# A change to a kernel

A Trainium2 kernel in Tile. Each change is traced through the code before it is run; then its result is given, and at the end why.

## The inputs

From the reference program:

~~~python
kernel_name = 'mk_sandwich_d2_jaxref_r4_773f9b'
~~~

The reference program's inputs, by name, type and shape:

~~~text
L0_attn_hidden_states: float32 [4, 512, 512]
L0_attn_in_proj_w: float32 [1024, 512]
L0_attn_gate_proj_w: float32 [1024, 512]
L0_attn_out_proj_w: float32 [512, 1024]
L0_attn_conv_weight: float32 [1024, 4]
L0_attn_conv_bias: float32 [1024]
L0_attn_dt_w: float32 [16, 64]
L0_attn_dt_b: float32 [16]
L0_attn_A_log: float32 [16, 64]
L0_attn_B: float32 [16, 64]
L0_attn_C: float32 [16, 64]
L0_attn_D: float32 [16, 64]
L0_ffn_gate_weight: float32 [8, 512]
L0_ffn_gate_up_weights: float32 [8, 704, 512]
L0_ffn_down_weights: float32 [8, 512, 352]
L0_ffn_shared_gate_up: float32 [1408, 512]
L0_ffn_shared_down: float32 [512, 704]
L1_attn_Wq: float32 [512, 2048]
L1_attn_Wk: float32 [512, 2048]
L1_attn_Wv: float32 [512, 2048]
L1_attn_Wa: float32 [512, 16]
L1_attn_ba: float32 [16]
L1_attn_Wb: float32 [512, 16]
L1_attn_bb: float32 [16]
L1_attn_Wg: float32 [512, 2048]
L1_attn_Wo: float32 [2048, 512]
L1_attn_qcw: float32 [2048, 4]
L1_attn_qcb: float32 [2048]
L1_attn_kcw: float32 [2048, 4]
L1_attn_kcb: float32 [2048]
L1_attn_vcw: float32 [2048, 4]
L1_attn_vcb: float32 [2048]
L1_attn_ln_w: float32 [128]
L1_attn_ln_b: float32 [128]
L1_ffn_switch_w: float32 [8, 262144]
L1_ffn_switch_b: float32 [8]
L1_ffn_w1: float32 [8, 32, 32]
L1_ffn_b1: float32 [8, 32]
L1_ffn_w2: float32 [8, 32, 32]
L1_ffn_b2: float32 [8, 32]
L1_ffn_w3: float32 [512, 512]
L1_ffn_b3: float32 [512]
~~~

## The kernel

This version passes the check below. Parts that the changes do not touch are left out, as marked.

~~~python
from contextlib import ExitStack
import numpy as np
import concourse.bass as bass
import concourse.tile as tile
from concourse import mybir
from concourse._compat import with_exitstack
F32 = mybir.dt.float32
I32 = mybir.dt.int32
U32 = mybir.dt.uint32
AF = mybir.ActivationFunctionType
ALU = mybir.AluOpType
AX = mybir.AxisListType
ENGINES = [getattr(mybir.EngineType, n) for n in ("PE", "DVE", "Activation", "Pool", "SP")]
P = 128
B, S, D = 4, 512, 512
NT = B * S // P
TPB = S // P
KD = D // P
EPS = 1e-5
CI, H1 = 1024, 16
NCT = CI // P
E, F, NX = 8, 352, 10
FCH = [(0, 128), (128, 128), (256, 96)]
NG = (2 * B * S + E * (P - 1)) // P
H2, CP = 16, P + 1
NPAIR = H2 // 2
BK, NCG = 32, 4
NM = BK // NCG
NB = P // BK
CHUNKS = [(c, j) for c in range(TPB) for j in range(2)]
UNITS = 2 * TPB
E2, HD = 8, 32
def _constants():
    i = np.arange(P)
    eye = np.eye(P)
    parts = {"ident": eye, "center": eye - 1.0 / P}
    row, col = i[:, None], i[None, :]
    parts["unit"] = np.stack(
        [i[:, None] // BK + NCG * np.arange(NM) == n for n in range(BK)], axis=2
    ).reshape(P, -1)
    dpad = np.zeros((P, TPB, CP))
    dpad[i, :, i + 1] = 1.0
    parts["dpad"] = dpad.reshape(P, -1)
    parts["half"] = i[:, None] // HD % 2 == np.arange(2)
    parts["ones"] = np.ones((P, P))
    parts["key"] = np.broadcast_to(E - np.arange(E), (P, E))
    pad1 = np.zeros((P, TPB, CP))
    pad1[:, :, 0] = 1.0
    parts["pad1"] = pad1.reshape(P, -1)
    at, n = {}, 0
# ... lines 51 to 63 stand in the diff
        self.users, self.tile = [], None
    def __call__(self):
        if self.tile is None:
            self.tile = self.make()
        return self.tile
class Op:
    def __init__(self, engine, us, due, trace, after, slots, landing):
        self.engine, self.us, self.due, self.trace = engine, us, due, trace
# ... lines 72 to 78 stand in the diff
    def slot(self, pool, tag, shape, bufs, free=False):
        late = pool is self.late
        def make():
            return (pool[0] if late else pool).tile(list(shape), F32, tag=tag, name=tag, bufs=bufs)
        slot = Slot(make, tag, late)
        queue = self.tags.setdefault(tag, {"bufs": bufs, "order": [], "live": [], "free": free})
        queue["order"].append(slot)
        return slot
    def op(self, engine, us, due, trace, after=(), slots=(), landing=0.0):
        after = [o for o in after if o]
        if any(slot.late for slot in slots):
            after.append(self.opening)
        op = Op(engine, us, due, trace, after, list(slots), landing)
        for slot in op.slots:
            slot.users.append(op)
        self.ops.append(op)
        return op
    def start(self, op, clock):
        at = max(clock, op.ready)
        taken = {}
        for slot in op.slots:
# ... lines 100 to 121 left out
        first = 0
# ... lines 123 to 162 left out
    def trace(self):
        nc, last = self.tc.nc, {}
        for ins in nc.cur_bb.bb.instructions:
            last[ins.engine] = ins.name
        for op in self.sequence():
            known = len(nc.cur_bb.bb.instructions)
            for slot in op.slots:
                slot()
            op.trace()
            for ins in nc.cur_bb.bb.instructions[known:]:
                if ins.engine not in ENGINES:
                    continue
                if ins.engine in last:
                    self.tc.add_manual_dep(
                        ins,
                        last[ins.engine],
                        mybir.DependencyInfo(
                            mybir.DependencyClass.NoSync, mybir.DependencyReason.DATA
                        ),
                        reason="planned order",
                    )
                last[ins.engine] = ins.name
@with_exitstack
def network(ctx: ExitStack, tc: tile.TileContext, a: dict, out: bass.AP):
    nc = tc.nc
    glob = ctx.enter_context(tc.tile_pool(name="glob", bufs=1))
    small = ctx.enter_context(tc.tile_pool(name="small", bufs=4))
    psum = ctx.enter_context(tc.tile_pool(name="psum", bufs=1, space=bass.MemoryType.PSUM))
    dram = ctx.enter_context(tc.tile_pool(name="dram", bufs=2, space=bass.MemoryType.DRAM))
    def ps(tag, shape=(P, 512)):
        return psum.tile(list(shape), F32, tag=tag, name=tag, bufs={"mm": 3, "tr": 3, "sq": 2}[tag])
    x_in = a["x"].rearrange("(i p) d -> i p d", p=P)
    early = ctx.enter_context(ExitStack())
    xp = early.enter_context(tc.tile_pool(name="xp", bufs=1))
    x = [xp.tile([P, D], F32, tag=f"x{i}", name=f"x{i}") for i in range(NT)]
    for i in range(TPB):
# ... lines 199 to 206 stand in the diff
    ident, ones = c("ident"), c("ones")
    xg = dram.tile([NG * P, D], F32, tag="xg", name="xg", bufs=1)
    yg = dram.tile([NG * P, D], F32, tag="yg", name="yg", bufs=1)
    xs = [dram.tile([P, D], F32, tag=f"xs{i}", name=f"xs{i}", bufs=1) for i in range(NT)]
    ys = [dram.tile([P, D], F32, tag=f"ys{i}", name=f"ys{i}", bufs=1) for i in range(NT)]
    mhalf = glob.tile([P, 1], F32, tag="mhalf", name="mhalf")
# ... lines 213 to 215 left out
        mv = small.tile([P, n, 2], F32, tag=f"mv{tag}", name="mv")
        for j, src in enumerate(srcs):
            st = small.tile([P, 6], F32, tag="st", name="st")
            nc.vector.bn_stats(st, src)
            nc.vector.bn_aggr(mv[:, j, :], st)
        rs = small.tile([P, n], F32, tag=f"rs{tag}", name="rs")
# ... lines 222 to 229 left out
        tp = ps("tr")
# ... lines 231 to 233 left out
    def norm_transposed(pool, dst, b):
        tiles = [x[b * TPB + i] for i in range(TPB)]
        mv, rs = stats(tiles, EPS, "x")
        for i in range(TPB):
            xn = pool.tile([P, D], F32, tag="xn", name="xn", bufs=2)
            normalise(xn, tiles[i], mv, rs, i)
            transposed(dst, xn, i)
        return mv, rs
    def residual(pool, i, y):
        mv, rs = stats([y], EPS, "r")
        yn = pool.tile([P, D], F32, tag="xn", name="yn", bufs=2)
        normalise(yn, y, mv, rs, 0)
        nc.gpsimd.tensor_tensor(x[i], x[i], yn, ALU.add)
    def project(dst, w, xT, n=KD):
        for k in range(n):
            nc.tensor.matmul(dst, lhsT=w(k), rhs=xT[:, k, :], start=k == 0, stop=k == n - 1)
    def conv_silu(pool, dst, p, w, bias):
        cv = pool.tile([P, S], F32, tag="cv", name="cv", bufs=2)
        nc.scalar.activation(cv, p, AF.Identity, bias=bias, scale=w[:, 3:4])
        for j in range(1, 4):
            nc.vector.scalar_tensor_tensor(
                cv[:, j:], p[:, : S - j], w[:, 3 - j : 4 - j], cv[:, j:], ALU.mult, ALU.add
            )
        sg = pool.tile([P, S], F32, tag="sg", name="sg", bufs=2)
        nc.scalar.activation(sg, cv, AF.Sigmoid)
        nc.gpsimd.tensor_tensor(dst, cv, sg, ALU.mult)
    def top2(pool, logits, g):
        def t(tag, shape):
            return pool.tile(shape, F32, tag=tag, name=tag, bufs=1)
# ... lines 263 to 270 left out
        ri = t("t2r", [P, g])
        nc.vector.tensor_reduce(ri, e, AX.X, ALU.add)
        nc.vector.reciprocal(ri, ri)
        hots, cur = [], e
        for k in range(2):
# ... lines 276 to 282 left out
            hot = t(f"t2h{k}", [P, g, E])
            nc.vector.tensor_tensor(hot, kk, bc(km), ALU.is_equal)
            hots.append(hot)
            if k == 0:
                cur = t("t2c", [P, g, E])
# ... lines 288 to 298 stand in the diff
            for w, name in ((w_in, "w_in"), (w_gate, "w_gate")):
                src = a[name].rearrange("(k p) c -> p k c", p=P)
                for k in range(KD):
                    nc.scalar.dma_start(w[:, k, :], src[:, k, :])
            src = a["w_out"].rearrange("(k p) d -> p k d", p=P)
            for k in range(0, NCT, 2):
# ... lines 305 to 393 stand in the diff
        with (
            tc.tile_pool(name="w2", bufs=2) as wp,
            tc.tile_pool(name="s2", bufs=1) as sp,
            tc.tile_pool(name="e2", bufs=2) as ep,
# ... lines 398 to 425 left out
                        pg, pu = ps("mm"), ps("mm")
# ... lines 427 to 433 left out
                    pd = ps("tr")
# ... lines 435 to 449 left out
                xT = home.tile([P, KD, S], F32, tag="xT", name="xT")
                norms.append(norm_transposed(sp, xT, b))
                lg = ps("sq")[:, : TPB * E]
# ... lines 453 to 474 left out
            def t(tag, shape, dtype=F32):
                return sp.tile(shape, dtype, tag=tag, name=tag)
# ... lines 477 to 481 left out
            inside = ps("sq")[:, : NT * E]
            nc.tensor.matmul(inside, lhsT=before, rhs=flat, start=True, stop=True)
            totals = ps("sq")[:, : NT * E]
# ... lines 485 to 503 left out
            tiles = t("tiles", [P, E])
# ... lines 505 to 533 left out
                gate = glob.tile([P, NT], F32, tag=f"gate{k}", name="gate")
# ... lines 535 to 550 left out
                xn = sp.tile([P, D], F32, tag="xn", name="row", bufs=2)
# ... lines 552 to 571 left out
                p = ps("tr")
# ... lines 573 to 576 left out
                pg, pu = ps("mm")[:, :F], ps("mm")[:, :F]
# ... lines 578 to 588 left out
                p = ps("tr")
# ... lines 590 to 597 left out
                pd = ps("sq")
# ... lines 599 to 614 left out
    def upper_layer(first):
        with (
            tc.tile_pool(name="b3", bufs=1, reuse_waits="tile") as bp,
            tc.tile_pool(name="p3", bufs=1, reuse_waits="tile") as pl,
        ):
# ... lines 620 to 650 left out
            def slot(tag, shape, bufs):
                return plan.slot(pl, tag, shape, bufs)
# ... lines 653 to 658 left out
            def bank(tag):
                return plan.slot(psum, tag, (P, 512), {"mm": 3, "tr": 3, "sq": 2}[tag], free=True)
# ... lines 661 to 664 left out
            def mm(dst, lhsT, rhs, start=True, stop=True):
                nc.tensor.matmul(dst, lhsT=lhsT, rhs=rhs, start=start, stop=stop)
            def rstd(rs, v, eps):
                nc.gpsimd.tensor_scalar(rs, v, eps, None, ALU.add)
                nc.gpsimd.tensor_tensor(rs, rs, mhalf.to_broadcast(list(rs.shape)), ALU.pow)
            def row_stats(src, where, due, after, us=0.7):
                mv, rs = (plan.slot(pl, n, [P, w], 6, free=True) for n, w in (("mv", 2), ("rs", 1)))
                def aggregate():
                    st = small.tile([P, 6], F32, tag="st", name="st")
# ... lines 674 to 680 stand in the diff
                return op(
                    "DVE",
                    us,
                    due,
                    lambda: nc.vector.tensor_scalar(
                        dst(), src(), mv()[:, 0:1], rs(), ALU.subtract, ALU.mult
                    ),
                    [r, *after],
                    [mv, rs, *where],
                )
            def columns(dst, src, i, due, after):
                tp = bank("tr")
                def turn():
                    for k in range(KD):
                        nc.tensor.transpose(one(tp(), k), one(src(), k), ident)
# ... lines 696 to 707 left out
            def shared_last(due):
# ... lines 709 to 712 left out
                def product(p, w, k, rhs, due, after, slots, stop):
                    return op("PE", 0.88, due, lambda: mm(p(), w(), rhs(), k == 0, stop), after, slots)
# ... lines 715 to 777 left out
                def renew():
                    first["close"]()
                    plan.late.append(
                        ctx.enter_context(
                            tc.tile_pool(name="l3", bufs=1, side="right", reuse_waits="tile")
# ... lines 783 to 785 left out
            def begin(b, due):
                xT = plan.slot(pl, "xT3", [P, KD, S], 3, free=True)
                turned, stored[b] = [], []
                for i in range(TPB):
# ... lines 790 to 820 left out
                    ad = op(
# ... lines 822 to 824 left out
                        lambda xr=xr, yr=yr: nc.gpsimd.tensor_tensor(xr(), xr(), yr(), ALU.add),
# ... lines 826 to 904 left out
                def keep():
                    nc.sync.dma_start(dd()[0], al().rearrange("h c t -> h (c t)"))
                    nc.sync.dma_start(dd()[1], ga())
                kept = op("SP", 0.2, due, keep, [sc], [al, ga, dd], landing=3.0)
                return {"xT": xT, "turned": turned, "dd": dd, "kept": kept, "nb": nb, "scaled": scaled}
# ... lines 910 to 916 stand in the diff
                for k in range(KD):
                    ops.append(
                        op(
                            "PE",
# ... lines 921 to 930 left out
            def prepare(seq, h, blocks, due):
# ... lines 932 to 954 left out
                    [m, seq["nb"]],
                )
# ... lines 957 to 963 stand in the diff
                        (1, qk, lambda: qk()[:, 0, :]),
                        (0, qk, lambda: qk()[:, 1, :]),
                        (2, vT, lambda: vT()),
                    )
                ):
                    d = due + 0.1 * n
                    w, cv, sg = slot("wh", [P, KD * P], 5), slot("cv", [P, S], 2), slot("sg", [P, S], 2)
# ... lines 971 to 974 left out
                    last = op(
# ... lines 976 to 982 left out
                        [p, cv],
                    )
# ... lines 985 to 991 stand in the diff
                                p()[:, : S - t],
                                cw[:, j, h, 3 - t : 4 - t],
                                cv()[:, t:],
# ... lines 995 to 1020 left out
                for half in range(2):
# ... lines 1022 to 1052 left out
                    masked.append(op("DVE", 0.7, due + 0.2, mask, [*pe, sc], [p, lp, m]))
                def give():
                    for n in range(NB):
                        at = q[n]
# ... lines 1057 to 1063 stand in the diff
                hd["kq"] = []
                for j in range(2):
                    hd["kq"].append(
# ... lines 1067 to 1089 left out
                def turn():
                    for cc in range(TPB - 1):
                        nc.tensor.transpose(one(tp(), cc), one(qk()[:, 0, :], cc), ident)
# ... lines 1093 to 1108 left out
            def solve(pair, heads, blocks, yi, free, due):
                lb, xb = slot("lb", [P, BK, BK], 1), slot("xb", [P, NM, BK], 1)
                def take():
                    flat = blocks().rearrange("j c n i t -> (j c n) (i t)")
                    for g in range(NCG):
                        nc.sync.dma_start(
# ... lines 1115 to 1121 stand in the diff
                    0.45,
                    due,
                    lambda: nc.gpsimd.tensor_copy(
                        xb(), c("unit").rearrange("p (m t) -> p m t", m=NM)
# ... lines 1126 to 1129 left out
                for i in range(BK - 1):
# ... lines 1131 to 1145 left out
                    d = due + 0.4 * i / BK
                    last = op("DVE", us, d, multiply, [last, ld], [lb, xb, term])
                    last = op("DVE", us, d, add, [last], [xb, term])
                solved = kept_slot("solved", [BK, NM, NCG, BK])
# ... lines 1150 to 1161 stand in the diff
                    return lps[u // TPB]()[at, u % TPB, 0, cols]
                def view(p, w):
                    return p()[:, : UNITS * w].rearrange("p (u c) -> p u c", c=w)
                turned = []
# ... lines 1166 to 1179 left out
                copies = {0: ("DVE", nc.vector.tensor_copy), 2: ("ACT", nc.scalar.copy)}
# ... lines 1181 to 1200 left out
                ps = {0: bank("tr"), 2: bank("tr")}
                def other(ps=ps):
                    for u in range(UNITS):
                        for n, p in ps.items():
# ... lines 1205 to 1211 stand in the diff
                        due + 0.05,
                        lambda n=n: yi[q[n], :, q[n + 1]],
                        lambda n=n, p=p: view(p, BK)[q[n]],
# ... lines 1215 to 1246 left out
            def recur(heads, yi, inverse, due):
# ... lines 1248 to 1250 left out
                for cc in range(TPB):
# ... lines 1252 to 1258 left out
                    for j, hd in enumerate(heads):
                        vT, lp, kq, gc, kt = hd["tiles"]
                        def error(j=j, p=p, vT=vT, kq=kq, st=st, cc=cc):
                            mm(half(p, j), one(vT(), cc), c("center"), True, not st)
                            if st:
                                mm(half(p, j), kq()[:, 0, cc - 1, :], st()[:, j, :], False, True)
# ... lines 1265 to 1271 stand in the diff
                                [p, r, vT, kq, *([st] if st else [])],
                            )
                        )
# ... lines 1275 to 1301 left out
                                mm(half(p, j), hd["tiles"][4]()[:, cc, :], u()[:, j, :])
# ... lines 1303 to 1308 left out
                            [p, u, st, *(hd["tiles"][4] for hd in heads)],
# ... lines 1310 to 1318 left out
                                        hd["tiles"][3]()[:, cc : cc + 1],
# ... lines 1320 to 1329 left out
                            [p, st, *([old] if old else []), *(hd["tiles"][3] for hd in heads)],
# ... lines 1331 to 1334 left out
                        vT, lp, kq, gc, kt = hd["tiles"]
# ... lines 1336 to 1357 left out
                    for j in range(2):
                        squares = lateslot("squares", [P, P], 1)
                        at = 2 * cc + j
# ... lines 1361 to 1367 stand in the diff
                                    o[cc]()[:, j, :],
                                    AF.Square,
                                    accum_out=ss()[:, at : at + 1],
# ... lines 1371 to 1375 left out
                return o, ss, outs, used
            def finish(seq, pair, o, ss, outs, y, due):
                rs = lateslot("rso", [P, UNITS], 2)
# ... lines 1379 to 1385 stand in the diff
                    h = 2 * pair + j
                    wg, wo = lateslot("wg", [P, KD * P], 2), lateslot("wo", [P, D], 2)
# ... lines 1388 to 1407 left out
                for j in range(2):
# ... lines 1409 to 1426 left out
                    def turn(p=p, j=j):
                        for cc in range(TPB):
                            nc.tensor.transpose(one(p(), cc), o[cc]()[:, j, :], ident)
# ... lines 1430 to 1441 left out
                    gated.append(
                        (
                            oT,
                            op(
# ... lines 1446 to 1448 left out
                                lambda oT=oT, gt=gt: nc.gpsimd.tensor_tensor(
# ... lines 1450 to 1496 left out
            def route(b, y, sums, due):
# ... lines 1498 to 1562 left out
                def t(tag, shape):
                    return lateslot(tag, shape, 1)
# ... lines 1565 to 1579 left out
                def choose():
# ... lines 1581 to 1584 left out
                    for k in range(2):
# ... lines 1586 to 1590 left out
                        if k == 0:
# ... lines 1592 to 1594 left out
                            now = cur()
                    nc.vector.tensor_tensor(
                        tmp(), hot(), ex().unsqueeze(1).to_broadcast([P, 2, E2]), ALU.mult
# ... lines 1598 to 1604 stand in the diff
                        pick(),
                        w12[:, 0].unsqueeze(1).to_broadcast([P, 2, HD, E2]),
                        hot().unsqueeze(2).to_broadcast([P, 2, HD, E2]),
# ... lines 1608 to 1660 left out
            def experts_of(b, r, due):
# ... lines 1662 to 1722 left out
                for i in range(TPB):
# ... lines 1724 to 1748 left out
                    ad = op(
# ... lines 1750 to 1752 left out
                        lambda xf=xf, yn=yn: nc.gpsimd.tensor_tensor(xf(), xf(), yn(), ALU.add),
# ... lines 1754 to 1790 left out
            plan.trace()
    state_space()
    upper_layer(experts())
def _by_channel(v, n):
# ... lines 1795 to 1801 stand in the diff
    dtw = t["L0_attn_dt_w"].reshape(CI)
# ... lines 1803 to 1810 stand in the diff
    for j in range(2):
        gu[j, :, :F] = shared[:, j * F : (j + 1) * F]
# ... lines 1813 to 1830 left out
    k2[:, P + E * NT : P + E * NT + NT] = np.arange(NT) * P
    k2[:, P + E * NT + NT :] = np.arange(NG)
    w12 = np.stack([t["L1_ffn_w1"].transpose(2, 1, 0), t["L1_ffn_w2"].transpose(2, 1, 0)], axis=1)
    b12 = np.stack([t["L1_ffn_b1"].T, t["L1_ffn_b2"].T], axis=1)
# ... lines 1835 to 1841 stand in the diff
        "w_out": t["L0_attn_out_proj_w"].T,
        "wr": _by_channel(t["L0_ffn_gate_weight"].T, KD),
# ... lines 1844 to 1872 left out
~~~

## The check

Each version is built for the chip and then run in the instruction-level simulator with its race detector on. The run must end, and the outputs must be finite and agree with the reference within bounds. A version can fail by a data race, a semaphore race, a deadlock, NaN or inf, wrong values, a read of memory that it has not written, or a refusal by the build. The simulator fills memory that was never written with NaN and refuses most reads of bytes that still belong to an earlier tile. Tile gives a tile its slot at its first write; tiles of one tag take their slots in the order in which the code first writes them, while other ready work may be reordered; a deadlock over slots is found when the kernel is built. The race detector takes semaphore waits and drains, with what follows from them, as order. Queue order serves between TensorE's matmuls and transposes, except in the row-tile case below; on another engine it does not order a compute instruction's write after an earlier compute instruction's read, whatever the distance. It also counts as data races, when nothing orders them, two engines on one PSUM bank and 32-partition quadrant, reads included; two matmuls from different row tiles of one tiling mode into one bank and quadrant; and two Pool instructions in which different Q7 cores both read or both write the same 16 partitions, the cores being counted from each operand's start partition. A wait on an engine's compute instruction covers its earlier compute instructions. Most reads of SBUF or PSUM bytes last written under another tensor's name are refused, padding included.

## Change 1, to the kernel above

~~~diff
--- before.py
+++ after.py
@@ -51,13 +51,9 @@
     for name, a in parts.items():
         at[name] = (n, n + a.shape[1])
         n += a.shape[1]
-    sel = np.zeros((H1, NCT, P))
-    for ct in range(NCT):
-        for half in range(2):
-            sel[2 * ct + half, ct, half * 64 : (half + 1) * 64] = 1.0
     packed = np.concatenate([np.asarray(a, np.float32) for a in parts.values()], axis=1)
-    return packed, at, sel.reshape(H1, -1).astype(np.float32)
-CONST, AT, SEL = _constants()
+    return packed, at
+CONST, AT = _constants()
 class Slot:
     def __init__(self, make, tag, late):
         self.make, self.tag, self.late = make, tag, late
@@ -72,7 +68,7 @@
         self.after, self.slots, self.landing = after, slots, landing
         self.then, self.missing, self.ready = [], 0, 0.0
 class Plan:
-    CROSS, DRAIN, AHEAD = 0.2, 0.2, 2.5
+    CROSS, DRAIN, AHEAD = 0.1, 0.2, 2.5
     def __init__(self, tc):
         self.tc, self.ops, self.tags = tc, [], {}
         self.late, self.opening = [], None
@@ -199,8 +195,6 @@
         nc.sync.dma_start(x[i], x_in[i])
     const = glob.tile([P, CONST.shape[1]], F32, tag="const", name="const")
     nc.scalar.dma_start(const, a["const"])
-    for i in range(TPB, NT):
-        nc.sync.dma_start(x[i], x_in[i])
     def c(name):
         lo, hi = AT[name]
         return const[:, lo:hi]
@@ -288,11 +282,9 @@
                 nc.vector.scalar_tensor_tensor(cur, hot, -2.0, e, ALU.mult, ALU.add)
         return e, ri, hots
     def state_space():
-        with tc.tile_pool(name="w1", bufs=1) as wp, tc.tile_pool(name="s1", bufs=2) as sp:
+        with tc.tile_pool(name="w1", bufs=1) as wp, tc.tile_pool(name="s1", bufs=1) as sp:
             prm = wp.tile([P, a["p1"].shape[1]], F32, tag="prm", name="prm")
             nc.scalar.dma_start(prm, a["p1"])
-            sel = wp.tile([H1, NCT * P], F32, tag="sel", name="sel")
-            nc.scalar.dma_start(sel, a["sel"])
             w_in = wp.tile([P, KD, CI], F32, tag="w_in", name="w_in")
             w_gate = wp.tile([P, KD, CI], F32, tag="w_gate", name="w_gate")
             w_out = wp.tile([P, NCT, D], F32, tag="w_out", name="w_out")
@@ -305,89 +297,343 @@
                 nc.scalar.dma_start(w_out[:, k : k + 2, :], src[:, k : k + 2, :])
             cw = prm[:, 0:32].rearrange("p (c k) -> p c k", k=4)
             cb, al, Bc, Cc, Dc = (prm[:, 32 + 8 * j : 40 + 8 * j] for j in range(5))
-            dtw = prm[:, 72:200].rearrange("p (c h) -> p c h", h=H1)
-            dtb = prm[:H1, 200:201]
+            dtw = prm[:, 72 : 72 + NCT * BK].rearrange("p (c h) -> p c h", h=BK)
+            dtb = prm[:, 72 + NCT * BK : 74 + NCT * BK]
             A = wp.tile([P, NCT], F32, tag="A", name="A")
             nc.scalar.activation(A, al, AF.Exp)
             nc.vector.tensor_scalar(A, A, -1.0, None, ALU.mult)
+            BC = wp.tile([P, NCT], F32, tag="BC", name="BC")
+            nc.vector.tensor_tensor(BC, Bc, Cc, ALU.mult)
             zero = wp.tile([P, D], F32, tag="zero", name="zero")
             nc.gpsimd.memset(zero, 0.0)
-            tiles = xg.rearrange("(j p) d -> p j d", p=P)
-            for j in range(0, NG, 13):
-                nc.sync.dma_start(
-                    tiles[:, j : j + 13, :], zero.unsqueeze(1).to_broadcast([P, 13, D])
-                )
+            plan = Plan(tc)
+            op = plan.op
+            HALF, LAST, OUT = 0.4, 0.2, 1.0
+            def slot(tag, shape, bufs):
+                return plan.slot(sp, tag, shape, bufs)
+            def bank(tag):
+                return plan.slot(psum, tag, (P, 512), {"mm": 3, "tr": 3, "sq": 2}[tag], free=True)
+            there = op("LD", 6.0, -9.0, lambda: None)
+            in_there = op("LD", 9.0, -9.0, lambda: None, [there])
+            gate_there = op("LD", 9.0, -9.0, lambda: None, [in_there])
+            out_there = op("LD", 9.0, -9.0, lambda: None, [gate_there])
+            def row_stats(src, where, due, after):
+                mv, rs = (plan.slot(sp, n, [P, w], 6, free=True) for n, w in (("mv", 2), ("rs", 1)))
+                def aggregate():
+                    st = small.tile([P, 6], F32, tag="st", name="st")
+                    nc.vector.bn_stats(st, src())
+                    nc.vector.bn_aggr(mv(), st)
+                def rstd():
+                    nc.gpsimd.tensor_scalar(rs(), mv()[:, 1:2], EPS, None, ALU.add)
+                    nc.gpsimd.tensor_tensor(rs(), rs(), mhalf, ALU.pow)
+                v = op("DVE", 0.9, due, aggregate, after, [mv, *where])
+                return mv, rs, op("POOL", 0.95, due, rstd, [v], [mv, rs])
+            def normalised(dst, src, st, where, due, us):
+                mv, rs, ready = st
+                return op(
+                    "DVE",
+                    us,
+                    due,
+                    lambda: nc.vector.tensor_scalar(
+                        dst(), src(), mv()[:, 0:1], rs(), ALU.subtract, ALU.mult
+                    ),
+                    [ready],
+                    [mv, rs, *where],
+                )
+            def product(p, lhsT, rhs, first, last, due, after, slots, us=0.88):
+                return op(
+                    "PE",
+                    us,
+                    due,
+                    lambda: nc.tensor.matmul(p(), lhsT=lhsT(), rhs=rhs(), start=first, stop=last),
+                    after,
+                    slots,
+                )
+            def clear(j, due):
+                tiles = xg.rearrange("(j p) d -> p j d", p=P)
+                op(
+                    "SP",
+                    0.42,
+                    due,
+                    lambda: nc.sync.dma_start(
+                        tiles[:, j : j + 3, :], zero.unsqueeze(1).to_broadcast([P, 3, D])
+                    ),
+                )
+            def decay_steps(half, X, made, d):
+                cts = sorted(X)
+                zp, zs = bank("sq"), slot("zs", [P, S], 1)
+                def steps():
+                    for j, ct in enumerate(cts):
+                        nc.tensor.matmul(
+                            zp()[j * BK : (j + 1) * BK, :],
+                            lhsT=dtw[:, ct, :],
+                            rhs=X[ct](),
+                            start=True,
+                            stop=True,
+                        )
+                last = op("PE", 2.3, d, steps, list(made.values()), [zp, zs, *X.values()])
+                last = op("ACT", 0.6, d, lambda: nc.scalar.copy(zs(), zp()), [last], [zp, zs])
+                zd, dd = (plan.slot(dram, n, [2 * NB, S], 2) for n in ("zd", "dtd"))
+                def store():
+                    for j in range(NB):
+                        nc.sync.dma_start(zd()[j * 2 : j * 2 + 2, :], zs()[j * BK : j * BK + 2, :])
+                last = op("SP", 1.7, d, store, [last], [zs, zd], landing=1.5)
+                z, w, s, q, r = (slot(n, [P, BK], 1) for n in ("sz", "sw", "sa", "sb", "sc"))
+                last = op(
+                    "SP",
+                    0.42,
+                    d,
+                    lambda: nc.sync.dma_start(z(), zd().rearrange("h (c t) -> (h c) t", t=BK)),
+                    [last],
+                    [zd, z],
+                    landing=2.5,
+                )
+                def before():
+                    nc.vector.tensor_scalar(z(), z(), dtb[:, half : half + 1], None, ALU.add)
+                    nc.vector.tensor_scalar(w(), z(), -1.0, None, ALU.mult)
+                    nc.vector.tensor_tensor(w(), w(), z(), ALU.min)
+                last = op("DVE", 0.4, d, before, [last], [z, w])
+                last = op(
+                    "ACT", 2.8, d, lambda: nc.scalar.activation(w(), w(), AF.Exp), [last], [w]
+                )
+                def softplus():
+                    nc.vector.tensor_scalar(s(), w(), 2.0, None, ALU.add)
+                    nc.vector.reciprocal(s(), s())
+                    nc.vector.tensor_tensor(s(), s(), w(), ALU.mult)
+                    nc.vector.tensor_tensor(q(), s(), s(), ALU.mult)
+                    nc.vector.tensor_scalar(r(), q(), 1.0 / 17.0, None, ALU.mult)
+                    for n in (15, 13, 11, 9, 7, 5, 3):
+                        nc.vector.scalar_tensor_tensor(r(), r(), 1.0 / n, q(), ALU.add, ALU.mult)
+                    nc.vector.scalar_tensor_tensor(r(), r(), 1.0, s(), ALU.add, ALU.mult)
+                    nc.vector.tensor_scalar(z(), z(), 0.0, 0.5, ALU.max, ALU.mult)
+                    nc.vector.tensor_tensor(r(), r(), z(), ALU.add)
+                    nc.vector.tensor_scalar(r(), r(), 2.0, None, ALU.mult)
+                last = op("DVE", 2.5, d, softplus, [last], [z, w, s, q, r])
+                kept = op(
+                    "SP",
+                    0.42,
+                    d,
+                    lambda: nc.sync.dma_start(dd().rearrange("h (c t) -> (h c) t", t=BK), r()),
+                    [last],
+                    [r, dd],
+                    landing=1.5,
+                )
+                return kept, dd
+            def sequence(b, due):
+                xT = slot("xT", [P, KD, S], 2)
+                turned = []
+                for i in range(TPB):
+                    xi = x[b * TPB + i]
+                    ld = there
+                    if b:
+                        ld = op(
+                            "SP",
+                            0.42,
+                            due - 0.8,
+                            lambda xi=xi, i=i: nc.sync.dma_start(xi, x_in[b * TPB + i]),
+                            landing=3.5,
+                        )
+                    d = due - 0.3 + 0.02 * i
+                    xn = slot("xn", [P, D], 2)
+                    st = row_stats(lambda xi=xi: xi, [xn], d, [ld])
+                    no = normalised(xn, lambda xi=xi: xi, st, [xn], d, 0.55)
+                    tp = bank("tr")
+                    def turn(tp=tp, xn=xn):
+                        for k in range(KD):
+                            nc.tensor.transpose(
+                                tp()[:, k * P : (k + 1) * P], xn()[:, k * P : (k + 1) * P], ident
+                            )
+                    t = op("PE", 0.6, d, turn, [no], [tp, xn, xT])
+                    turned.append(
+                        op(
+                            "ACT",
+                            0.6,
+                            d,
+                            lambda tp=tp, i=i: nc.scalar.copy(
+                                xT()[:, :, i * P : (i + 1) * P],
+                                tp().rearrange("p (k t) -> p k t", k=KD),
+                            ),
+                            [t],
+                            [tp, xT],
+                        )
+                    )
+                def projection(w, ready, ct, d, into):
+                    p, last = bank("mm"), None
+                    for k in range(KD):
+                        last = product(
+                            p,
+                            lambda k=k: w[:, k, ct * P : (ct + 1) * P],
+                            lambda k=k: xT()[:, k, :],
+                            k == 0,
+                            k == KD - 1,
+                            d,
+                            [*turned, ready, last],
+                            [p, xT, *into],
+                        )
+                    return p, last
+                G, gated, after = [], [], []
+                for half in range(2):
+                    cts = range(half * NB, half * NB + NB)
+                    at = due + (LAST if b == B - 1 else HALF) * half
+                    X, made = {}, {}
+                    for ct in cts:
+                        d = at + 0.03 * (ct % NB)
+                        cv, sg = slot("cv", [P, S], 2), slot("sg", [P, S], 2)
+                        xc = slot("X", [P, S], 9)
+                        p, last = projection(w_in, in_there, ct, d, [cv, sg, xc])
+                        last = op(
+                            "ACT",
+                            0.78,
+                            d,
+                            lambda p=p, cv=cv, ct=ct: nc.scalar.activation(
+                                cv(), p(), AF.Identity, bias=cb[:, ct : ct + 1], scale=cw[:, ct, 3:4]
+                            ),
+                            [last],
+                            [p, cv],
+                        )
+                        for t in range(1, 4):
+                            last = op(
+                                "DVE",
+                                0.75,
+                                d,
+                                lambda p=p, cv=cv, ct=ct, t=t: nc.vector.scalar_tensor_tensor(
+                                    cv()[:, t:],
+                                    p()[:, : S - t],
+                                    cw[:, ct, 3 - t : 4 - t],
+                                    cv()[:, t:],
+                                    ALU.mult,
+                                    ALU.add,
+                                ),
+                                [last],
+                                [p, cv],
+                            )
+                        last = op(
+                            "ACT",
+                            0.63,
+                            d,
+                            lambda cv=cv, sg=sg: nc.scalar.activation(sg(), cv(), AF.Sigmoid),
+                            [last],
+                            [cv, sg],
+                        )
+                        X[ct] = xc
+                        made[ct] = op(
+                            "POOL",
+                            1.3,
+                            d,
+                            lambda cv=cv, sg=sg, xc=xc: nc.gpsimd.tensor_tensor(
+                                xc(), cv(), sg(), ALU.mult
+                            ),
+                            [last],
+                            [cv, sg, xc],
+                        )
+                    kept, dd = decay_steps(half, X, made, at + 0.15)
+                    after.append(kept)
+                    gates = {}
+                    for ct in cts:
+                        d = at + 0.15 + 0.03 * (ct % NB)
+                        g = slot("G", [P, S], 16)
+                        p, last = projection(w_gate, gate_there, ct, d, [g])
+                        G.append(g)
+                        gates[ct] = op(
+                            "ACT",
+                            0.6,
+                            d,
+                            lambda p=p, g=g: nc.scalar.activation(g(), p(), AF.Sigmoid),
+                            [last],
+                            [p, g],
+                        )
+                    dps, das = ([slot(n, [P, S], m) for _ in cts] for n, m in (("dp", 5), ("da", 6)))
+                    d = at + 0.3
+                    loads = []
+                    for ct, dp in zip(cts, dps):
+                        def spread(ct=ct, dp=dp, dd=dd):
+                            h = 2 * (ct % NB)
+                            nc.sync.dma_start(
+                                dp(), dd()[h : h + 2].unsqueeze(1).to_broadcast([2, P // 2, S])
+                            )
+                        loads.append(op("SP", 0.42, d, spread, [kept], [dd, dp], landing=3.0))
+                    def decays(cts=cts, dps=dps, das=das):
+                        for ct, dp, da in zip(cts, dps, das):
+                            nc.scalar.activation(da(), dp(), AF.Exp, scale=A[:, ct : ct + 1])
+                    ready = op("ACT", 5.1, d, decays, loads, [*dps, *das])
+                    for n, ct in enumerate(cts):
+                        xc, g, dp, da = X[ct], G[ct], dps[n], das[n]
+                        d = at + 0.3 + 0.05 * n
+                        st = slot("state", [P, S], 2)
+                        last = op(
+                            "DVE",
+                            0.7,
+                            d,
+                            lambda dp=dp, xc=xc, ct=ct: nc.vector.scalar_tensor_tensor(
+                                dp(), dp(), BC[:, ct : ct + 1], xc(), ALU.mult, ALU.mult
+                            ),
+                            [ready, made[ct]],
+                            [dp, xc],
+                        )
+                        last = op(
+                            "DVE",
+                            1.3,
+                            d,
+                            lambda dp=dp, da=da, st=st: nc.vector.tensor_tensor_scan(
+                                st(), da(), dp(), 0.0, ALU.mult, ALU.add
+                            ),
+                            [last],
+                            [dp, da, st],
+                        )
+                        last = op(
+                            "DVE",
+                            0.7,
+                            d,
+                            lambda st=st, xc=xc, ct=ct: nc.vector.scalar_tensor_tensor(
+                                st(), xc(), Dc[:, ct : ct + 1], st(), ALU.mult, ALU.add
+                            ),
+                            [last],
+                            [st, xc],
+                        )
+                        gated.append(
+                            op(
+                                "POOL",
+                                1.3,
+                                d,
+                                lambda g=g, st=st: nc.gpsimd.tensor_tensor(
+                                    g(), st(), g(), ALU.mult
+                                ),
+                                [last, gates[ct]],
+                                [g, st],
+                            )
+                        )
+                for i in range(TPB):
+                    n, d = b * TPB + i, due + OUT + 0.08 * i + (0.3 if b == B - 2 else 0.0)
+                    ends = b == B - 1
+                    po = bank("tr" if ends and i >= 2 else "sq")
+                    last, yn = None, slot("yn", [P, D], 2)
+                    for ct in range(NCT):
+                        last = product(
+                            po,
+                            lambda ct=ct, i=i: G[ct]()[:, i * P : (i + 1) * P],
+                            lambda ct=ct: w_out[:, ct, :],
+                            ct == 0,
+                            ct == NCT - 1,
+                            d - 0.4 if ends and ct < NB else d,
+                            [*(gated[:NB] + after if ends and ct < NB else gated), out_there, last],
+                            [po, G[ct]],
+                        )
+                    st = row_stats(po, [po, yn], d, [last])
+                    no = normalised(yn, po, st, [po, yn], d, 0.82)
+                    ad = op(
+                        "POOL",
+                        1.3,
+                        d,
+                        lambda n=n, yn=yn: nc.gpsimd.tensor_tensor(x[n], x[n], yn(), ALU.add),
+                        [no],
+                        [yn],
+                    )
+                    op("SP", 0.42, d, lambda n=n: nc.sync.dma_start(xs[n], x[n]), [ad], landing=3.0)
             for b in range(B):
-                xT = sp.tile([P, KD, S], F32, tag="xT", name="xT")
-                norm_transposed(sp, xT, b)
-                X = []
-                for ct in range(NCT):
-                    p = ps("mm")
-                    project(p, lambda k: w_in[:, k, ct * P : (ct + 1) * P], xT)
-                    xc = sp.tile([P, S], F32, tag="X", name="X", bufs=12)
-                    conv_silu(sp, xc, p, cw[:, ct, :], cb[:, ct : ct + 1])
-                    X.append(xc)
-                zp = ps("sq")[:H1, :]
-                for ct in range(NCT):
-                    nc.tensor.matmul(
-                        zp, lhsT=dtw[:, ct, :], rhs=X[ct], start=ct == 0, stop=ct == NCT - 1
-                    )
-                dt = softplus(sp, zp, dtb)
-                G = []
-                for ct in range(NCT):
-                    p = ps("mm")
-                    project(p, lambda k: w_gate[:, k, ct * P : (ct + 1) * P], xT)
-                    g = sp.tile([P, S], F32, tag="G", name="G", bufs=10)
-                    nc.scalar.activation(g, p, AF.Sigmoid)
-                    G.append(g)
-                for ct in range(NCT):
-                    one = slice(ct, ct + 1)
-                    dp = ps("tr")
-                    nc.tensor.matmul(
-                        dp, lhsT=sel[:, ct * P : (ct + 1) * P], rhs=dt, start=True, stop=True
-                    )
-                    da = sp.tile([P, S], F32, tag="da", name="da")
-                    nc.scalar.activation(da, dp, AF.Exp, scale=A[:, one])
-                    u = sp.tile([P, S], F32, tag="u", name="u")
-                    nc.vector.scalar_tensor_tensor(u, dp, Bc[:, one], X[ct], ALU.mult, ALU.mult)
-                    st = sp.tile([P, S], F32, tag="state", name="state")
-                    nc.vector.tensor_tensor_scan(st, da, u, 0.0, ALU.mult, ALU.add)
-                    dx = sp.tile([P, S], F32, tag="dx", name="dx")
-                    nc.scalar.activation(dx, X[ct], AF.Identity, scale=Dc[:, one])
-                    nc.vector.scalar_tensor_tensor(dx, st, Cc[:, one], dx, ALU.mult, ALU.add)
-                    nc.gpsimd.tensor_tensor(G[ct], dx, G[ct], ALU.mult)
-                for i in range(TPB):
-                    po = ps("sq")
-                    for ct in range(NCT):
-                        nc.tensor.matmul(
-                            po,
-                            lhsT=G[ct][:, i * P : (i + 1) * P],
-                            rhs=w_out[:, ct, :],
-                            start=ct == 0,
-                            stop=ct == NCT - 1,
-                        )
-                    residual(sp, b * TPB + i, po)
-                    nc.sync.dma_start(xs[b * TPB + i], x[b * TPB + i])
-    def softplus(pool, zp, bias):
-        def t(tag):
-            return pool.tile([H1, S], F32, tag=tag, name=tag, bufs=1)
-        z, w, s, q, r = t("sz"), t("sw"), t("ss"), t("sq_"), t("sr")
-        nc.vector.tensor_scalar(z, zp, bias, None, ALU.add)
-        nc.scalar.activation(w, zp, AF.Abs, bias=bias)
-        nc.scalar.activation(w, w, AF.Exp, scale=-1.0)
-        nc.vector.tensor_scalar(s, w, 2.0, None, ALU.add)
-        nc.vector.reciprocal(s, s)
-        nc.vector.tensor_tensor(s, s, w, ALU.mult)
-        nc.vector.tensor_tensor(q, s, s, ALU.mult)
-        nc.vector.tensor_scalar(r, q, 1.0 / 17.0, None, ALU.mult)
-        for n in (15, 13, 11, 9, 7, 5, 3):
-            nc.vector.scalar_tensor_tensor(r, r, 1.0 / n, q, ALU.add, ALU.mult)
-        nc.vector.scalar_tensor_tensor(r, r, 1.0, s, ALU.add, ALU.mult)
-        nc.vector.tensor_scalar(z, z, 0.0, 0.5, ALU.max, ALU.mult)
-        nc.vector.tensor_tensor(r, r, z, ALU.add)
-        dt = pool.tile([H1, S], F32, tag="dt", name="dt", bufs=2)
-        nc.vector.tensor_scalar(dt, r, 2.0, None, ALU.mult)
-        return dt
+                sequence(b, float(b))
+            for j in range(NG // 3):
+                clear(3 * j, 0.8 + 0.2 * j)
+            plan.trace()
     def experts():
         later = ctx.enter_context(ExitStack())
         lp = later.enter_context(tc.tile_pool(name="t2", bufs=1, side="right"))
@@ -674,7 +920,7 @@
                     nc.vector.bn_stats(st, src())
                     nc.vector.bn_aggr(mv(), st)
                 s = op("DVE", us + 0.2, due, aggregate, after, [mv, *where])
-                r = op("POOL", 0.85, due, lambda: rstd(rs(), mv()[:, 1:2], EPS), [s], [mv, rs])
+                r = op("POOL", 0.95, due, lambda: rstd(rs(), mv()[:, 1:2], EPS), [s], [mv, rs])
                 return mv, rs, r
             def normalised(dst, src, st, where, due, us=0.66, after=()):
                 mv, rs, r = st
@@ -910,7 +1156,7 @@
             def load(dst, src, due, after=(), landing=3.5, view=lambda v: v, slots=()):
                 def fetch():
                     nc.sync.dma_start(view(dst()), src() if callable(src) else src)
-                return op("SP", 0.1, due, fetch, after, [dst, *slots], landing=landing)
+                return op("SP", 0.42, due, fetch, after, [dst, *slots], landing=landing)
             def projected(w, weight, seq, due, after, into):
                 p = bank("mm")
                 ops = []
@@ -957,7 +1203,7 @@
                 def scan():
                     flat = m().rearrange("p c t -> p (c t)")
                     nc.vector.tensor_tensor_scan(flat, ag()[:, 0, :], flat, 0.0, ALU.mult, ALU.add)
-                sc = op("DVE", 1.35, due, scan, [d1, ld], [m, ag])
+                sc = op("DVE", 1.25, due, scan, [d1, ld], [m, ag])
                 done = {}
                 for n, (j, dst, view) in enumerate(
                     (
@@ -985,7 +1231,7 @@
                     for t in range(1, 4):
                         last = op(
                             "DVE",
-                            0.68,
+                            0.75,
                             d,
                             lambda p=p, cv=cv, j=j, t=t: nc.vector.scalar_tensor_tensor(
                                 cv()[:, t:],
@@ -1057,7 +1303,7 @@
                         nc.sync.dma_start(
                             blocks()[h % 2, :, n].rearrange("c i t -> i c t"), lp()[at, :, 0, at]
                         )
-                hd["given"] = op("SP", 0.3, due + 0.2, give, masked, [lp, blocks], landing=2.5)
+                hd["given"] = op("SP", 1.8, due + 0.2, give, masked, [lp, blocks], landing=1.4)
                 kq, gc = slot("kq", [P, 2, TPB - 1, P], 4), slot("gc", [P, TPB], 4)
                 def g():
                     return ag()[:, 1, :].rearrange("p (c t) -> p c t", c=TPB)
@@ -1115,7 +1361,7 @@
                             lb()[g * BK : (g + 1) * BK].rearrange("p i t -> p (i t)"), flat
                         )
                 ld = op(
-                    "SP", 0.3, due, take, [hd["given"] for hd in heads], [lb, blocks], landing=3.0
+                    "SP", 1.75, due, take, [hd["given"] for hd in heads], [lb, blocks], landing=3.4
                 )
                 last = op(
                     "POOL",
@@ -1150,12 +1396,12 @@
                 def give():
                     for g in range(NCG):
                         nc.sync.dma_start(solved()[:, :, g, :], xb()[g * BK : (g + 1) * BK])
-                gv = op("SP", 0.3, due + 0.4, give, [last], [xb, solved], landing=2.5)
+                gv = op("SP", 2.5, due + 0.4, give, [last], [xb, solved], landing=1.4)
                 def back():
                     view = solved().rearrange("(u n) m g t -> n (m g) u t", n=NB)
                     for n in range(NB):
                         nc.sync.dma_start(yi[q[n], :, q[n]], view[n])
-                return op("SP", 0.3, due + 0.4, back, [gv, *free], [solved], landing=3.0)
+                return op("SP", 1.85, due + 0.4, back, [gv, *free], [solved], landing=0.5)
             def merge(heads, yi, solved, free, due):
                 lps = [hd["lp"] for hd in heads]
                 def lower(u, at, cols):
@@ -1205,7 +1451,7 @@
                             m = n + 1
                             mm(view(p, BK)[q[n], u, :], wt()[q[m], u, :], yi[q[m], u, q[m]])
                         mm(view(ps[0], BK)[q[1], u, :], yi[q[1], u, q[1]], wt()[q[1], u, :])
-                pe = op("PE", 1.4, due + 0.05, other, one_side, [*ps.values(), wt])
+                pe = op("PE", 1.55, due + 0.05, other, one_side, [*ps.values(), wt])
                 level = [
                     moved(
                         n,
@@ -1265,7 +1511,7 @@
                         pe.append(
                             op(
                                 "PE",
-                                0.42 if st else 0.16,
+                                0.53 if st else 0.27,
                                 d,
                                 error,
                                 [state, hd["v"], hd["kq"][0] if st else None],
@@ -1361,7 +1607,7 @@
                         outs.append(
                             op(
                                 "ACT",
-                                0.5,
+                                0.35,
                                 d + 0.15,
                                 lambda cc=cc, j=j, at=at, squares=squares: nc.scalar.activation(
                                     squares(),
@@ -1379,7 +1625,7 @@
                 def scale():
                     rstd(rs(), ss(), EPS)
                     nc.gpsimd.tensor_scalar(rs(), rs(), -(float(P) ** 0.5), None, ALU.mult)
-                sc = op("POOL", 2.2, due, scale, outs, [ss, rs])
+                sc = op("POOL", 2.4, due, scale, outs, [ss, rs])
                 gates, gated = [], []
                 ws, wos = [], []
                 for j in range(2):
@@ -1598,7 +1844,7 @@
                     )
                     nc.vector.tensor_reduce(gate(), tmp(), AX.X, ALU.add)
                     nc.vector.tensor_scalar(gate(), gate(), ri(), None, ALU.mult)
-                v = op("DVE", 2.8, d, choose, [v], [ri, ex, mk, kk, cur, hot, tmp, gate])
+                v = op("DVE", 3.4, d, choose, [v], [ri, ex, mk, kk, cur, hot, tmp, gate])
                 mask = c("half")
                 def inner():
                     nc.vector.tensor_tensor(
@@ -1795,7 +2041,7 @@
     return v.reshape(n, P, -1).transpose(1, 0, 2).reshape(P, -1)
 def _arrays(t):
     f = np.float32
-    p1 = np.zeros((P, 201), f)
+    p1 = np.zeros((P, 74 + NCT * BK), f)
     p1[:, 0:32] = _by_channel(t["L0_attn_conv_weight"], NCT)
     for j, name in enumerate(("conv_bias", "A_log", "B", "C", "D")):
         p1[:, 32 + 8 * j : 40 + 8 * j] = _by_channel(t[f"L0_attn_{name}"].reshape(CI), NCT)
@@ -1803,8 +2049,9 @@
     for ct in range(NCT):
         for half in range(2):
             r = slice(half * 64, half * 64 + 64)
-            p1[r, 72 + ct * H1 + 2 * ct + half] = dtw[ct * P + half * 64 :][:64]
-    p1[:H1, 200] = t["L0_attn_dt_b"]
+            p1[r, 72 + ct * BK + half] = dtw[ct * P + half * 64 :][:64]
+    for half in range(2):
+        p1[:, 72 + NCT * BK + half] = t["L0_attn_dt_b"][half * 8 + np.arange(P) // 16]
     shared = t["L0_ffn_shared_gate_up"].T
     gu = np.empty((NX, D, 2 * F), f)
     dn = np.empty((NX, F, D), f)
@@ -1835,7 +2082,6 @@
     arrays = {
         "x": t["L0_attn_hidden_states"].reshape(B * S, D),
         "const": CONST,
-        "sel": SEL,
         "p1": p1,
         "w_in": t["L0_attn_in_proj_w"].T,
         "w_gate": t["L0_attn_gate_proj_w"].T,
~~~

### Trace

1. The hunks in order:
- `_constants` drops `sel` and `SEL`, and `CROSS` goes from 0.2 to 0.1.
- The up-front loads of `x[4..15]` go.
- `state_space` opens `s1` with `bufs=1`, drops the `sel` tile, and reslices `prm` (`dtw` becomes `[P, 8, 32]`, `dtb` becomes two columns). It adds `BC`.
- Its body becomes a `Plan`, with SBUF tags xT, xn, cv, sg, X, G, dp, da, state, yn, zs, sz, sw, sa, sb, sc, mv, rs. PSUM tags are mm, tr, sq. DRAM tags are zd, dtd.
- `softplus` moves inside.
- In `upper_layer` only cost and landing numbers change.
- `_arrays` builds the new `p1` and drops `sel`.

2. Are any dropped names still read? `sel` had its tile, DMA and array entry, and all three go. `CONST, AT = _constants()` unpacks the two returned values. `softplus` was called only in the removed body. Nothing printed is left dangling.

3. Do the `p1` columns line up? NCT = 8 and BK = 32, so `dtw` covers columns 72 to 328 and `dtb` covers 328 and 329. The width is `74 + NCT * BK` = 330. For ct = 0, half = 1, rows 64..127 fill column 73; for ct = 7 they fill 72+224+1 = 297. The other 30 columns of each block are zero from `np.zeros`, so no NaN enters the product.

4. The dt matmuls: `zp()[j * BK : (j + 1) * BK, :]` has j = 0..3, with lhsT `[128, 32]` and rhs `[128, 512]`. The outputs start at partitions 0, 32, 64 and 96 and fill one 2 KiB bank. Does the second `start=True` wipe the first result? The Trainium skill's PSUM page says the clear covers only the quadrants the matmul writes and leaves the data alone; each group is one matmul besides. K = 128 puts all four in the same row tile, so the row-tile conflict does not arise. The four write all 128 partitions before `nc.scalar.copy(zs(), zp())` reads them.

5. Store and reload: j = 0 writes `zd` rows 0..1 from `zs` partitions 0..1, and j = 3 writes rows 6..7 from partitions 96..97. `zd` is `[8, 512]`, so it is complete. The load view `(h c) t` gives 8*16 = 128 partitions of 32. Partition p belongs to head p//16, matching the bias `half * 8 + np.arange(P) // 16`. For half = 1, p = 127 this is head 15. DRAM write then read goes through Tile's tracked tiles, which supply the completion wait.

6. Arithmetic: `w = min(-z, z)` is -|z|, and Exp gives e^-|z|. s = w/(w+2), then the odd series from 1/17 down to 1/3, then (r+1)*s is atanh(s). Adding max(z,0)/2 and doubling gives the same softplus as the removed code. Finite.

7. Spread: ct = 5 in half 1 gives h = 2, so `dd()[2:4]` goes to 64 partitions each, which is heads 10 and 11 of channel tile 5. Source `[2, 64, 512]` and destination `[128, 512]` hold equal counts in the same order. Would the builder reject the differing ranks? No printed line decides that and the Trainium skill does not say. A source may repeat, by its DMA page. This stays a small risk.

8. Recurrence: u was dt*B*X, then y = C*state + D*X. Now `dp *= BC * X` and `st = D*X + st`. C is constant per partition, so it passes through the linear scan. `decays` reads `dp` before the in-place product, which lists `ready`; `made[ct]` supplies X. `G` is written by Sigmoid, and `gates[ct]` is a dependency of the Pool product.

9. Late binding: lambdas in loops take `p=p, cv=cv, ct=ct, t=t` or similar. `projection`, `decay_steps` and `product` hold their own locals. `X = {}` rebinds per half, so `steps` for half 0 keeps ct 0..3. `G` is one list per sequence, ct = 0..7.

10. x loads: for b = 1, i = 0 the SP op writes `x[4]`, and `row_stats` lists `ld`. The last trip, b = 3, i = 3, writes `x[15]`. b = 0 uses the four loads kept outside. All 16 are written before their statistics and their residual adds.

11. Can the banks lock? In the last sequence, output groups for i = 0, 1 take both `sq` banks with early products for ct < 4, and then need the second half's G. That half's `zp` also needs `sq`. The early products list `gated[:NB] + after`, and `after` holds both `kept` ops, each behind its `zp` copy. So both `zp` banks have been evacuated first. Groups i = 2, 3 take two of three `tr` banks after all transposes of that sequence. The chain through `last` orders ct 3 before ct 4. The cycle does not form.

12. SBUF slots: da has 6 and each `decays` needs 4, so two must be freed by the previous half's scans, which need nothing later. dp has 5, taken load by load in creation order. X has 9 for two halves of 4. G's 16 hold two sequences; the third waits for products that depend only on the first. sz to sc have one slot each and form a single chain per half. No cycle here.

13. Space in bytes per partition:
- s1: xT 16384, xn/cv/sg 12288, X 18432, G 32768, dp 10240, da 12288, state and yn 8192, zs 2048, five small 640, mv/rs padded 384; sum 113664.
- w1: 1320+64+49152+2048 = 52584.
- x is 32768 and const 1682*4 = 6728.

The total is 205744 against about 208 KiB, leaving about 7,000 for `small` and the rest of `glob`, whose printed tiles are tens of bytes each. It fits narrowly.

14. Clearing: NG = 5112//128 = 39, so 13 ops of 3 tiles cover 0..38. `zero` is memset before the plan. Later writers of `xg` are ordered by Tile's tracking.

15. "LD" ops trace nothing. The scheduler's handling of that name is in left-out lines, as is any effect of the changed costs on the second plan's order.

16. Weighing: no printed line gives wrong data, an unordered access or a missing writer. The riskiest new access is the early output accumulation sharing `sq` with `zp`, closed by `gated[:NB] + after`. Left open are the tight space and the rank difference of the spread DMA. The forecast is a pass.

Verdict before the run: it passes the check (chance of passing: 77 in 100).

### Result

The version passed the check. It also gave the right result on a Trainium2 chip.

## Why change 1 passed

A near version produced NaN or inf:

~~~text
NonfiniteError: dtd_495 has 65536 nan elements, 100%
~~~

From that version to this one (the hunks that bear on the fault; 6 others are left out):

~~~diff
--- before.py
+++ after.py
@@ -546,5 +547,5 @@
                     loads = []
                     for ct, dp in zip(cts, dps):
-                        def spread(ct=ct, dp=dp):
+                        def spread(ct=ct, dp=dp, dd=dd):
                             h = 2 * (ct % NB)
                             nc.sync.dma_start(
~~~

Every DMA that `sequence` and `decay_steps` make is recorded as a closure and issued only at `plan.trace()`, after each `sequence(b, ...)` has returned. `kept, dd = decay_steps(...)` rebinds `dd` on the second trip of `for half in range(2)`. The line that keeps the first half right is `def spread(ct=ct, dp=dp, dd=dd)`, which fixes the DRAM tile when the closure is made.

The near version has `def spread(ct=ct, dp=dp)`. Its first-half spreads, which wait on the first half's `kept`, look up `dd` at trace time and find the second half's `dtd` tile. The plan has ordered nothing against that tile's store, and memory never written is NaN in the simulator.

The count in the message fits this read: a whole `dtd` tile is 8 x 512 = 4096 elements, but `dd()[h : h + 2].unsqueeze(1).to_broadcast([2, P // 2, S])` reads 2 x 64 x 512 = 65536, all NaN. The message names the tensor, not the closure, but in the new `state_space` only `spread` reads a `dtd` tile. The binding rule is plain Python and comes from the code; the NaN fill is the checker's rule.

Here each spread reads two rows of its own half's `dd`, stored whole by `dd().rearrange("h (c t) -> (h c) t", t=BK)` behind `[kept]`.

The trace in hindsight. Step 9 asked the deciding question, late binding, but only with "or similar". It never named `dd`, the one shared name rebound per half and read inside a deferred DMA. Step 16 then gave the riskiest access as the `sq` sharing with `zp`, which the near run does not bear out. Steps 3, 13 and 14 recount correctly: column 297, 205744 bytes with about 7,000 left, and 13 clears of 3 tiles.

The pass settles the rank doubt of step 7, the narrow space of step 13, and the slots and banks of steps 11 and 12. Step 15 rested on left-out scheduler lines; the result shows only that this build came through.

To carry over. When straight-line code becomes closures traced later, list every name that a loop rebinds, including results unpacked from a helper call, and check that each closure reading it binds it as a default argument.
